# A change to a kernel

A Trainium2 kernel in Tile. Each change is traced through the code before it is run; then its result is given, and at the end why.

## The inputs

From the reference program:

~~~python
kernel_name = 'mk_cond_resid_d2_seqx_r4_6b2098'
_drawn_inputs = setup_inputs
def setup_inputs(seed: int=0):
    np.random.seed(seed)
    _w = jnp.asarray
    def _rec_inputs():
        import jax
        import jax.numpy as jnp
        _rk = jax.random.key(seed)
        x = -0.0003929 + 0.9999 * jax.random.normal(jax.random.fold_in(_rk, 1), (128, 64, 256), jnp.float32)
        _lenS = 64 - jax.random.randint(jax.random.fold_in(_rk, 7), (128,), 0, max(1, 64 // 4) + 1, jnp.int32)
        _lenS2 = 64 - jax.random.randint(jax.random.fold_in(_rk, 8), (128,), 0, max(1, 64 // 4) + 1, jnp.int32)
        itok_B_0_2 = jax.random.randint(jax.random.fold_in(_rk, 11), (128,), 0, 3, jnp.int32)
        condB_zX = jax.random.uniform(jax.random.fold_in(_rk, 12), (128,), jnp.float32, 0.0, 0.983423)
        condB_zY = jax.random.uniform(jax.random.fold_in(_rk, 13), (128,), jnp.float32, 0.0, 0.979075)
        condB_zR = jax.random.uniform(jax.random.fold_in(_rk, 14), (128,), jnp.float32, 0.0, 0.9968)
        return (x, itok_B_0_2, condB_zX, condB_zY, condB_zR)
    x, itok_B_0_2, condB_zX, condB_zY, condB_zR = _rec_inputs()
    def _L0_cond_setup():
        import jax, jax.numpy as jnp
        import numpy as np
        B, S, D, F, E = (8, 512, 256, 1024, 5)
        def _dense(x, wi_, wo_):
            return jax.nn.relu(x @ wi_) @ wo_
        key = jax.random.key(seed)
        ks = jax.random.split(key, 9)
        sc = 0.02
        return {'hidden_states': jax.random.normal(ks[0], (B, S, D), jnp.float32), 'type_label': jax.random.randint(ks[1], (B,), 0, E, jnp.int32), 'wi': jax.random.normal(ks[2], (E, D, F), jnp.float32) * sc, 'wo': jax.random.normal(ks[3], (E, F, D), jnp.float32) * sc, 'swi': jax.random.normal(ks[4], (2, D, F), jnp.float32) * sc, 'swo': jax.random.normal(ks[5], (2, F, D), jnp.float32) * sc, 'g1': jax.random.normal(ks[6], (3 * D, D), jnp.float32) * sc, 'g2': jax.random.normal(ks[7], (D, 3), jnp.float32) * sc}
    _L0_cond_all = _L0_cond_setup()
    _L0_cond_in = {k: v for k, v in _L0_cond_all.items() if k in ('wi', 'wo', 'swi', 'swo', 'g1', 'g2')}
    del _L0_cond_all
    def _L1_cond_setup():
        import jax, jax.numpy as jnp
        import numpy as np
        key = jax.random.key(seed)
        k1, k2, k3, k4 = jax.random.split(key, 4)
        B, H, W = (64, 256, 256)
        return {'y': jax.random.uniform(k1, (B, H, W), dtype=jnp.float32), 'zX': jax.random.uniform(k2, (B, 1), dtype=jnp.float32), 'zY': jax.random.uniform(k3, (B, 1), dtype=jnp.float32), 'zR': jax.random.uniform(k4, (B, 1), dtype=jnp.float32), 'dx': 1, 'dy': 1}
    _L1_cond_all = _L1_cond_setup()
    _L1_cond_in = {k: v for k, v in _L1_cond_all.items() if k in ()}
    del _L1_cond_all
    return {'x': x, 'itok_B_0_2': itok_B_0_2, 'condB_zX': condB_zX, 'condB_zY': condB_zY, 'condB_zR': condB_zR, 'L0_cond_wi': _L0_cond_in['wi'], 'L0_cond_wo': _L0_cond_in['wo'], 'L0_cond_swi': _L0_cond_in['swi'], 'L0_cond_swo': _L0_cond_in['swo'], 'L0_cond_g1': _L0_cond_in['g1'], 'L0_cond_g2': _L0_cond_in['g2']}
def setup_inputs(seed=0):
    import zlib
    import numpy as np
    out = dict(_drawn_inputs(seed))
    spreads = {}
    factors = {'L0_cond_g1': 8.0, 'L0_cond_g2': 8.0}
    for name, (base, spread) in spreads.items():
        noise = np.random.default_rng([zlib.crc32(name.encode()), seed]).standard_normal(out[name].shape)
        drawn = base * np.exp(spread * noise) if base else spread * noise
        out[name] = jnp.asarray(drawn.astype(out[name].dtype))
    for name, factor in factors.items():
        out[name] = (out[name] * factor).astype(out[name].dtype)
    return out
~~~

## The kernel

This version passes the check below. Parts that the changes do not touch are left out, as marked.

~~~python
from contextlib import ExitStack
import concourse.bass as bass
import concourse.tile as tile
from concourse import mybir
from concourse._compat import with_exitstack
from concourse.masks import make_identity
F32 = mybir.dt.float32
F32R = mybir.dt.float32r
I32 = mybir.dt.int32
AF = mybir.ActivationFunctionType
ALU = mybir.AluOpType
AX = mybir.AxisListType
SP = mybir.EngineType.SP
P = 128
B, S, D, F = 128, 64, 256, 1024
NE = 5
NF = F // P
NQ = NF // 2
NB = 4
NU = B // NB + NE * (NB - 1) // NB
NSLOT = NU * NB
NBIG = (B // NB - NE + 2) // 2
NSURE = B // NB + 1 - 2 * NBIG
GROUPS = [(2 * NB * g, 2 * NB) for g in range(NBIG)] + [(u * NB, NB) for u in range(2 * NBIG, NU)]
NG = len(GROUPS)
NRUN = NBIG + NSURE
ST = 4
NT = S // ST
NP = NT // 2
N = ST * B
# ... lines 31 to 33 left out
B11, B21, B22, T1, T2, T3, T4 = range(7)
@with_exitstack
def cond_resid_kernel(ctx: ExitStack, tc: tile.TileContext, xg, xs, xn, itok, z, we, ws, g1, g2, out):
    nc = tc.nc
    const = ctx.enter_context(tc.tile_pool(name="const", bufs=1))
    wpool = ctx.enter_context(tc.tile_pool(name="wpool", bufs=1))
    win = ctx.enter_context(tc.tile_pool(name="win", bufs=2))
    pool4 = ctx.enter_context(tc.tile_pool(name="pool4", bufs=25))
    small = ctx.enter_context(tc.tile_pool(name="small", bufs=16))
    opool = ctx.enter_context(tc.tile_pool(name="opool", bufs=4))
    ppool = ctx.enter_context(tc.tile_pool(name="ppool", bufs=6, space=bass.MemoryType.PSUM))
    pseed = ctx.enter_context(tc.tile_pool(name="pseed", bufs=2, space=bass.MemoryType.PSUM))
    dram = ctx.enter_context(tc.tile_pool(name="dram", bufs=1, space=bass.MemoryType.DRAM))
    eo_d = dram.tile([NSLOT * NT, ST * D], F32, name="eo_d")
    wi_d = [dram.tile([P, 2, 7, P], F32, name=f"wi_d{i}") for i in range(2 * NQ)]
    def psum(name):
        return ppool.tile([P, 512], F32, tag="ps", name=name)
    def seeded(name):
        return pseed.tile([P, 512], F32, tag="pb", name=name)
    def slot4(name, dtype=F32R):
        return pool4.tile([P, 2, 512], dtype, tag="t4", name=name)
    def slot2(name, dtype=F32):
        return small.tile([P, 512], dtype, tag="s2", name=name)
    def mm(out_ap, lhsT, rhs, start, stop):
        tc.keep_in_program_order(
            nc.tensor.matmul(out_ap, lhsT=lhsT, rhs=rhs, start=start, stop=stop, skip_group_check=True)
        )
    class Ordered:
        on = False
# ... lines 63 to 70 left out
    vec, act, gps = (Ordered(engine) for engine in (nc.vector, nc.scalar, nc.gpsimd))
    def in_order(on):
        Ordered.on = on
    def dma(dst, src):
        tc.keep_in_program_order(nc.sync.dma_start(dst, src))
    def split(dst_hi, dst_lo, src, lo_eng):
        act.activation(dst_hi, src, AF.Copy)
        lo_eng.tensor_tensor(dst_lo, src, dst_hi.bitcast(F32), ALU.subtract)
    wsr, wop, wip = {}, {}, {}
    def load_ws(u, c0=0, c1=512):
        if u not in wsr:
            wsr[u] = slot4(f"wsr{u}", F32)
        e, q = divmod(u, NQ)
        dma(wsr[u][:, :, c0:c1], ws[e, :, 2 * q : 2 * q + 2, c0:c1])
    def split_wo(u):
        wop[u] = wpool.tile([P, 2, 2, D], F32R, name=f"wo{u}")
        split(wop[u][:, :, 0, :], wop[u][:, :, 1, :], wsr[u][:, :, 256:512], vec)
    wsum = {}
    def sum_wi(u, eng):
        r = wsr[u]
        s = wsum[u] = slot2(f"wsum{u}")
        s1, s2, s3, s4 = (s[:, i * P : (i + 1) * P] for i in range(4))
        a11, a12, a21, a22 = (r[:, i, j * P : (j + 1) * P] for i in range(2) for j in range(2))
        eng.tensor_tensor(s1, a21, a22, ALU.add)
        eng.tensor_tensor(s2, s1, a11, ALU.subtract)
        eng.tensor_tensor(s3, a11, a21, ALU.subtract)
        eng.tensor_tensor(s4, a12, s2, ALU.subtract)
    def split_wi(u):
        r = wsr[u]
        w = win.tile([P, 2, 7, P], F32R, tag="w", name=f"wi{u}")
        a22, s = r[:, 1, P : 2 * P], wsum.pop(u)
        for b0, b1, src in ((A11, A22, r[:, 0, 0:256]), (A22, S1, a22), (S1, S4 + 1, s)):
            dst = w[:, :, b0:b1, :].rearrange("p h b c -> p h (b c)")
            split(dst[:, 0, :], dst[:, 1, :], src, vec)
        wip[u] = w
    def keep_wi(u):
        dma(wi_d[u], wip[u].bitcast(F32))
    def load_wi(n, q):
        u = (n % 2) * NQ + q
        w = win.tile([P, 2, 7, P], F32R, tag="w", name=f"wi{n}_{q}")
        dma(w.bitcast(F32), wi_d[u])
        wip[n * NQ + q] = w
    xraw, xop, xsum = {}, {}, {}
    def load_x(p, order=((0, 0), (1, 0), (0, 1), (1, 1))):
        for k, l in order:
            xraw[p, k, l] = slot2(f"xr{p}_{k}{l}")
            dma(xraw[p, k, l], xs[2 * p + l, :, k, :])
    def sum_x(p, i, eng):
        b11, b12, b21, b22 = (xraw[p, k, l] for k in range(2) for l in range(2))
        if i == T1:
            xsum[p, T1] = slot2(f"xt{p}_1")
            eng.tensor_tensor(xsum[p, T1], b12, b11, ALU.subtract)
        elif i == T2:
            xsum[p, T2] = slot2(f"xt{p}_2")
            eng.tensor_tensor(xsum[p, T2], b22, xsum[p, T1], ALU.subtract)
        elif i == T3:
            xsum[p, T3] = slot2(f"xt{p}_3")
            eng.tensor_tensor(xsum[p, T3], b22, b12, ALU.subtract)
        else:
            xsum[p, T4] = slot2(f"xt{p}_4")
            eng.tensor_tensor(xsum[p, T4], b21, xsum[p, T2], ALU.subtract)
    def split_x(p, i, eng):
        src = {B11: (0, 0), B21: (1, 0), B22: (1, 1)}
        src = xraw[(p,) + src[i]] if i in src else xsum[p, i]
        x = xop[p, i] = slot4(f"x{p}_{i}")
        split(x[:, 0, :], x[:, 1, :], src, eng)
    load_x(0, ((0, 0),))
    load_ws(0, 0, 256)
    load_x(0, ((1, 0),))
# ... lines 140 to 145 stand in the diff
    for i in range(2):
        pw = seeded(f"pm_idle{i}")
        for _ in range(NWARM // 2):
            mm(pw, idle[:, :P], idle, True, True)
    it_i = const.tile([P, 1], I32, name="it_i")
    nc.gpsimd.dma_start(it_i, itok)
    zt = const.tile([P, 3], F32, name="zt")
    g1t = opool.tile([P, ST + 2, D], F32, tag="yb", name="g1t")
    g2t = const.tile([P, 2, 3], F32, name="g2t")
    ident = const.tile([P, P], F32, name="ident")
    tab = const.tile([1, NSLOT + NU + 1], I32, name="tab")
    gidx = const.tile([P, NT], I32, name="gidx")
    gone = const.tile([P, 1], I32, name="gone")
    def order_batches():
        make_identity(nc, ident)
        tri = const.tile([P, P], F32, name="tri")
        gps.memset(tri, 1.0)
        gps.affine_select(
            out=tri, in_=tri, compare_op=ALU.is_gt, fill=0.0, base=0, pattern=[[1, P]], channel_multiplier=-1
        )
        ones = const.tile([P, P], F32, name="ones")
        gps.memset(ones, 1.0)
        io_i = const.tile([P, NSLOT], I32, name="io_i")
        gps.iota(io_i, pattern=[[1, NSLOT]], base=0, channel_multiplier=0)
# ... lines 170 to 172 left out
        gps.iota(bc_i, pattern=[[0, 1]], base=0, channel_multiplier=1)
# ... lines 174 to 181 left out
        pm = psum("pm_cnt")
        mm(pm[:, 0:NE], tri, oh, True, True)
        mm(pm[:, NE : 2 * NE], ones, oh, True, True)
# ... lines 185 to 187 left out
        vec.tensor_scalar(cnt, pm[:, NE : 2 * NE], float(NB - 1), None, ALU.add)
# ... lines 189 to 210 left out
        slot = const.tile([P, 1], F32, name="slot")
        vec.tensor_reduce(slot, rank, AX.X, ALU.add)
        gf = const.tile([P, NT], F32, name="gf")
        slot16 = const.tile([P, 1], F32, name="slot16")
        vec.tensor_scalar(slot16, slot, float(NT), None, ALU.mult)
        vec.tensor_scalar(gf, io[:, :NT], slot16, None, ALU.add)
        vec.tensor_copy(gidx, gf)
        vec.tensor_scalar(gone, gf[:, 0:1], float(ST), None, ALU.mult)
# ... lines 219 to 221 left out
        pm3 = psum("pm_perm")
        mm(pm3[0:1, 0:NSLOT], bc, own, True, True)
        vec.memset(tab, 0)
        vec.tensor_copy(tab[:, 0:NSLOT], pm3[0:1, 0:NSLOT])
        first = io[0:1, :].rearrange("p (g j) -> p g j", j=NB)[:, :, 0:1].rearrange("p g j -> p (g j)")
        ge = [const.tile([1, NU], F32, name=f"ge{i}") for i in range(2)]
        gt = const.tile([1, NU], F32, name="gt")
        vec.tensor_scalar(ge[0], first, base[0:1, 1:2], None, ALU.is_ge)
        vec.tensor_scalar(ge[1], first, base[0:1, NE : NE + 1], float(NE - 1), ALU.is_lt, ALU.mult)
        for e in range(2, NE):
            vec.tensor_scalar(gt, first, base[0:1, e : e + 1], None, ALU.is_ge)
            vec.tensor_add(ge[0], ge[0], gt)
        for e in range(NE + 1, 2 * NE):
            vec.tensor_scalar(gt, first, base[0:1, e : e + 1], None, ALU.is_ge)
# ... lines 236 to 238 left out
    def clear_spare():
        zero = pool4.tile([P, ST * D], F32, tag="t4", name="zero")
        vec.memset(zero, 0.0)
        r0, r1 = GROUPS[NRUN][0] * NT, NSLOT * NT
        for r in range(r0, r1, P):
            n = min(P, r1 - r)
            dma(eo_d[r : r + n, :], zero[:n, :])
# ... lines 246 to 249 left out
    def load_group_x(g):
        skip = "the table's entries are bounded on the chip"
        s0, n = GROUPS[g]
        xr = group_tile(g, [P, n, 2 * S], F32, f"gxr{g}")
        gval[g] = nc.values_load(
            tab[0:1, NSLOT + s0 // NB : NSLOT + s0 // NB + 1], engines=(SP,), min_val=0, max_val=NE - 1,
            skip_runtime_bounds_check_because=skip,
        )
        for j0 in range(0, n, NB):
            _, vals = nc.values_load_multi_w_load_instructions(
                tab[0:1, s0 + j0 : s0 + j0 + NB], engines=(SP,), min_val=0, max_val=B - 1,
                skip_runtime_bounds_check_because=skip,
            )
            for j in range(NB):
                dma(xr[:, j0 + j, :], xg[bass.ds(vals[j], 1), :, :].rearrange("o p k -> p (o k)"))
        gxr[g] = xr
    def load_group_w(g):
        for h in range(NQ):
            r = slot4(f"gwr{g}_{h}", F32)
            dma(r, we[bass.ds(gval[g], 1), :, 2 * h : 2 * h + 2, :].rearrange("o p f c -> p (o f) c"))
# ... lines 270 to 273 left out
    def load_first_group():
        load_group_x(0)
        for f in range(NF):
            graw[0, f] = slot2(f"gwr0_{f}")
            dma(graw[0, f], we[bass.ds(gval[0], 1), :, f, :].rearrange("o p c -> p (o c)"))
    def split_group_x(g):
        hi = group_tile(g, [P, 2, GROUPS[g][1], S], F32R, f"gxh{g}")
        lo = group_tile(g, [P, 2, GROUPS[g][1], S], F32R, f"gxl{g}")
        src = gxr.pop(g).rearrange("p j (k s) -> p k j s", k=2)
        act.activation(hi, src, AF.Copy)
        gps.tensor_tensor(lo, src, hi.bitcast(F32), ALU.subtract)
        gx[g] = (hi.rearrange("p k j s -> p k (j s)"), lo.rearrange("p k j s -> p k (j s)"))
    def split_group_w(g, f):
        w = slot4(f"gw{g}_{f}")
        split(w[:, 0, :], w[:, 1, :], graw[g, f], vec)
        gw[g, f] = w
    eot, yb, sh = {}, {}, {}
    wgt = const.tile([P, 3], F32, name="wgt")
    cz = const.tile([P, 3], F32, name="cz")
    gate_in = {}
    def gather(dst, src, idx):
        nc.gpsimd.indirect_dma_start(
            out=dst, out_offset=None, in_=src, in_offset=bass.IndirectOffsetOnAxis(ap=idx, axis=0)
        )
    def load_eo(t):
        eot[t] = pool4.tile([P, ST * D], F32, tag="t4", name=f"eo{t}")
        gather(eot[t], eo_d[:, :], gidx[:, t : t + 1])
    def load_y(t):
        yb[t] = opool.tile([P, ST + 2, D], F32, tag="yb", name=f"yb{t}")
        dma(yb[t][:, 2:, :], xn[:, t * ST : (t + 1) * ST, :])
    def load_gate():
        eog = small.tile([P, D], F32, tag="s2", name="eog")
        gather(eog, eo_d.rearrange("r (s d) -> (r s) d", d=D)[:, :], gone)
        gate_in["eo"] = eog
    def gate_shared():
        g = gate_in["s"] = small.tile([P, 4, P], F32, tag="s2", name="gis")
        pt = psum("pt_s")
        for i in range(4):
            tc.keep_in_program_order(
                nc.tensor.transpose(
                    pt[:, i * P : (i + 1) * P], sh[0, i // 2][:, 0, (i % 2) * P : (i % 2 + 1) * P], ident
# ... lines 315 to 317 left out
    def gate_expert():
        g = gate_in["e"] = small.tile([P, 2, P], F32, tag="s2", name="gie")
        pt = psum("pt_e")
# ... lines 321 to 325 left out
    def gate_hidden():
        gh = gate_in["h"] = small.tile([P, 2, P], F32, tag="s2", name="gh")
        ph = psum("pgh")
        src = [gate_in["e"][:, i, :] for i in range(2)] + [gate_in["s"][:, i, :] for i in range(4)]
        for m in range(2):
            for i in range(6):
                mm(ph[:, m * P : (m + 1) * P], g1t[:, i, m * P : (m + 1) * P], src[i], i == 0, i == 5)
        vec.tensor_scalar(gh.rearrange("p m c -> p (m c)"), ph[:, 0 : 2 * P], 0.0, None, ALU.max)
    def gate_weights():
        pl = psum("pl")
        for m in range(2):
            mm(pl[:, 0:3], gate_in["h"][:, m, :], g2t[:, m, :], m == 0, m == 1)
# ... lines 338 to 341 left out
        vec.tensor_scalar(nmx, nmx, -1.0, None, ALU.mult)
        act.activation(lg, lg, AF.Exp, bias=nmx)
        sm = const.tile([P, 1], F32, name="sm")
        vec.tensor_reduce(sm, lg, AX.X, ALU.add)
        vec.reciprocal(sm, sm)
        vec.tensor_scalar(wgt, lg, sm, None, ALU.mult)
    def step_factors():
        vec.tensor_add(cz[:, 0:1], zt[:, 0:1], zt[:, 1:2])
        vec.tensor_scalar(cz[:, 0:1], cz[:, 0:1], -2.0, 1.0, ALU.mult, ALU.add)
        vec.tensor_add(cz[:, 0:1], cz[:, 0:1], zt[:, 2:3])
        vec.tensor_scalar(cz[:, 1:2], zt[:, 2:3], -1.0, None, ALU.mult)
        vec.tensor_scalar(cz[:, 2:3], zt[:, 1:2], 2.0, None, ALU.mult)
    def add_y(t, src, j, rows):
        y = yb[t][:, 2 + rows[0] : 2 + rows[-1] + 1, :]
        vec.scalar_tensor_tensor(y, src, wgt[:, j : j + 1], y, ALU.mult, ALU.add)
    def start_y(t, half):
        e = eot[t].rearrange("p (s d) -> p s d", d=D)
        add_y(t, e[:, 2 * half : 2 * half + 2, :], 0, (2 * half, 2 * half + 1))
    def halo(t):
        if t == 0:
            act.activation(yb[0][:, 1:2, :], yb[0][:, 3:4, :], AF.Copy)
        else:
            act.activation(yb[t][:, 0:2, :], yb[t - 1][:, ST : ST + 2, :], AF.Copy)
    dif = {}
    def half_rows(t, half):
# ... lines 367 to 392 stand in the diff
    def begin_row(r):
        c = yb[NT - 1][:, r, :]
        a, q, zy[r] = (end_tile(f"end_{n}{r}") for n in "aqz")
# ... lines 396 to 403 stand in the diff
        vec.scalar_tensor_tensor(q, a, zt[:, 0:1], q, ALU.mult, ALU.add)
        if r == ST:
            part[r + 1] = end_tile("end_p")
            act.activation(part[r + 1], c, AF.Copy, scale=cz[:, 2:3])
        part[r] = q
        if r <= ST:
            gps.tensor_add(q, q, zy[r - 1])
    def end_row(r, queue):
        if r <= ST:
            gps.tensor_add(part[r], part[r], zy[r + 1])
        queue.dma_start(out[:, ST * (NT - 1) + r - 2, :], part[r])
    ha, hb, accs, late = {}, {}, {}, []
    def product(dst, w, i, x, start, stop):
        for j, (wp, xp) in enumerate(((0, 0), (0, 1), (1, 0))):
            mm(dst, w[:, wp, i, :], x[:, xp, :], start and j == 0, stop and j == 2)
    def hidden(store, key, src):
        h = slot4(f"h{key[0]}_{key[1]}{'ab'[store is hb]}")
        act.activation(h[:, 0, :], src, AF.Relu)
        vec.scalar_tensor_tensor(h[:, 1, :], src, 0.0, h[:, 0, :].bitcast(F32), ALU.max, ALU.subtract)
        store[key] = h
    def run(work):
        for w in work:
            w()
    def finish_late():
        run(late)
        late.clear()
    def unit(n, q, gaps, hooks):
        p, e = divmod(n, 2)
        w = wip.pop(n * NQ + q)
        f = 2 * q
        pa = psum(f"pa{n}_{q}")
        pb = seeded(f"pb{n}_{q}")
        product(pa, w, A11, xop[p, B11], True, False)
        act.activation(pb, pa, AF.Copy)
        finish_late()
        run(gaps[0])
        run(hooks[0])
        product(pb, w, S2, xop[p, T2], False, False)
        product(pa, w, A12, xop[p, B21], False, True)
        u2 = slot2(f"u2_{n}_{q}")
        act.activation(u2, pb, AF.Copy)
        hidden(ha, (n, f), pa)
        run(gaps[1])
        run(hooks[1])
        product(pb, w, S3, xop[p, T3], False, False)
        pd = psum(f"pd{n}_{q}")
        product(pd, w, S1, xop[p, T1], True, False)
        u3 = slot2(f"u3_{n}_{q}")
        act.activation(u3, pb, AF.Copy)
        c22 = slot2(f"c22_{n}_{q}")
        vec.tensor_tensor(c22, pd, u3, ALU.add)
        run(gaps[2])
        run(hooks[2])
        product(pb, w, A22, xop[p, T4], False, True)
        product(pd, w, S4, xop[p, B22], False, True)
        hidden(hb, (n, f + 1), c22)
        hidden(ha, (n, f + 1), pb)
# ... lines 461 to 496 stand in the diff
        def one(f):
            key = n, l, i
            if key not in accs:
                accs[key] = ppool.tile([P, 2, D], F32, tag="ps", name=f"acc{n}_{l}{i}")
            h, wo = store[n, f], wop[e * NQ + f // 2][:, f % 2, :, :]
            cols = slice(i * P, (i + 1) * P)
            if wide and n == 2 * NP - 1:
                for j in range(2):
                    mm(accs[key][:, 0, :], h[:, 0, cols], wo[:, j, :], f == 0 and j == 0, False)
            elif wide:
                mm(accs[key], h[:, 0, cols], wo, f == 0, False)
            else:
                mm(accs[key][:, 0, :], h[:, 1, cols], wo[:, 0, :], False, f == NF - 1)
                if f == NF - 1:
                    evacuate(n, l, i)
# ... lines 512 to 517 stand in the diff
    def evacuate(n, l, i):
        p, e = divmod(n, 2)
        t = 2 * p + l
        acc = accs.pop((n, l, i))
        if p == 0:
            if (t, e) not in sh:
                sh[t, e] = pool4.tile([P, ST, D], F32, tag="t4", name=f"sh{t}_{e}")
            o = sh[t, e][:, i, :]
            act.activation(o, acc[:, 0, :], AF.Copy)
            vec.tensor_add(o, acc[:, 1, :], o)
        else:
            for half in (0,) if n == 2 * NP - 1 else (1, 0):
                add_y(t, acc[:, half, :], 1 + e, (i, i))
    def shared_item(n, before, bg):
# ... lines 532 to 574 stand in the diff
        begin_row(ST + 1)
        end_row(ST + 1, nc.sync)
        end_row(ST, nc.scalar)
    hbuf, gacc, total = {}, {}, []
    def up(g, f):
        w, (xh, xl), cols = gw[g, f], gx[g], GROUPS[g][1] * S
        ps = (seeded if f % 2 and cols == 512 else psum)(f"up{g}_{f}")
        todo = [(k, wp, xx) for k in range(2) for wp, xx in ((0, xh), (0, xl), (1, xh))]
        for i, (k, wp, xx) in enumerate(todo):
            mm(ps[:, :cols], w[:, wp, k * P : (k + 1) * P], xx[:, k, :], i == 0, i == len(todo) - 1)
        hi = slot2(f"gh{g}_{f}", F32R)
        lo = slot2(f"gl{g}_{f}", F32R) if cols == 512 else hi[:, 256:512]
        act.activation(hi[:, :cols], ps[:, :cols], AF.Relu)
        vec.scalar_tensor_tensor(
            lo[:, :cols], ps[:, :cols], 0.0, hi[:, :cols].bitcast(F32), ALU.max, ALU.subtract
        )
        hbuf[g, f] = hi, lo
    def down(g, fs):
        w = [gw.pop((g, f)) for f in fs]
        m = GROUPS[g][1] * S // P
        h = [hbuf.pop((g, f)) for f in fs]
        if fs[0] == 0:
            gacc[g] = [ppool.tile([P, 2, D], F32, tag="ps", name=f"gacc{g}_{i}") for i in range(m)]
        for i in range(m):
            for j, f in enumerate(fs):
                mm(gacc[g][i], h[j][0][:, i * P : (i + 1) * P], w[j][:, :, 256:512], f == 0, False)
        for i in range(m):
            for j, f in enumerate(fs):
                mm(gacc[g][i][:, 0, :], h[j][1][:, i * P : (i + 1) * P], w[j][:, 0, 256:512], False, f == NF - 1)
            if fs[-1] == NF - 1:
                store_group(g, i)
        if fs[-1] == NF - 1:
            del gacc[g]
    def store_group(g, i):
        acc = gacc[g][i]
        o = small.tile([P, D], F32, tag="s2", name=f"ge{g}_{i}")
        if g < NRUN - 1:
            act.activation(o, acc[:, 0, :], AF.Copy)
            vec.tensor_add(o, acc[:, 1, :], o)
        else:
            both = small.tile([P, 2, D], F32, tag="s2", name=f"gb{g}_{i}")
            act.activation(both, acc, AF.Copy)
            gps.tensor_add(o, both[:, 0, :], both[:, 1, :])
        r0 = GROUPS[g][0] * S + i * P
        rows = eo_d.rearrange("r (s d) -> (r s) d", d=D)[r0 : r0 + P, :]
        dma(rows, o)
    def ahead(g, f):
        if g >= NRUN:
            return
        if f == 0:
            if g == NRUN - 3:
                slots = nc.values_load(
                    tab[0:1, NSLOT + NU : NSLOT + NU + 1], min_val=0, max_val=NSLOT,
                    skip_runtime_bounds_check_because="the table's entries are bounded on the chip",
                )
                total.append(slots)
            if g + 1 < NRUN:
# ... lines 632 to 637 stand in the diff
            if f == 4:
                split_group_x(g + 1)
            split_group_w(g + 1, f)
        elif f < 7:
            if f < 4:
                sum_x(1, T1 + f, gps)
            split_x(1, (B11, B21, T2, T3, T1, T4, B22)[f], vec)
    def stream(g0, g1):
        steps = [(g, tuple(range(f, f + LAG))) for g in range(g0, g1) for f in range(0, NF, LAG)]
        for i in range(len(steps) + 1):
            if i < len(steps):
                for f in steps[i][1]:
                    ahead(steps[i][0], f)
                    up(steps[i][0], f)
            if i >= 1:
                down(*steps[i - 1])
# ... lines 654 to 683 stand in the diff
        (3, 0): [load_first_group],
        (NQ, 0): [lambda: split_group_x(0)] + [lambda f=f: split_group_w(0, f) for f in range(FIRST)],
# ... lines 686 to 694 stand in the diff
            split_group_x(g)
            for f in range(NF):
                split_group_w(g, f)
            stream(g, g + 1)
    def ahead_w(n):
        return {
            (q, 3): [lambda m=n + (q + 2) // NQ, r=(q + 2) % NQ: load_wi(m, r)]
            for q in range(NQ)
            if n * NQ + q + 2 < 2 * NP * NQ
        }
    def join(*parts):
        bg = {}
        for part in parts:
# ... lines 708 to 793 stand in the diff
    import numpy as np
    from concourse.bass_utils import run_bass_kernel_spmd
    x = np.asarray(x)
    def weights(wi, wo):
        wi, wo = np.asarray(wi), np.asarray(wo)
        e = wi.shape[0]
        a = wi.reshape(e, 2, P, NF, P).transpose(0, 2, 3, 1, 4).reshape(e, P, NF, 2 * P)
        b = wo.reshape(e, NF, P, D).transpose(0, 2, 1, 3)
        return np.ascontiguousarray(np.concatenate([a, b], axis=-1))
    arrays = {
        "xg": np.ascontiguousarray(x.reshape(B, S, 2, P).transpose(0, 3, 2, 1)).reshape(B, P, 2 * S),
        "xs": np.ascontiguousarray(x.reshape(B, NT, ST, 2, P).transpose(1, 4, 3, 2, 0)).reshape(NT, P, 2, ST * B),
        "xn": np.ascontiguousarray(x),
        "itok": np.ascontiguousarray(np.asarray(itok_B_0_2).reshape(B, 1)),
        "z": np.ascontiguousarray(np.stack([np.asarray(v) for v in (condB_zX, condB_zY, condB_zR)], axis=1)),
        "we": weights(L0_cond_wi, L0_cond_wo),
        "ws": weights(L0_cond_swi, L0_cond_swo),
        "g1": np.ascontiguousarray(np.asarray(L0_cond_g1).reshape(6, P, D).transpose(1, 0, 2)),
        "g2": np.ascontiguousarray(np.asarray(L0_cond_g2).reshape(2, P, 3).transpose(1, 0, 2)),
    }
    nc = bacc.Bacc("TRN2", target_bir_lowering=False, num_devices=1)
    args = [
        nc.dram_tensor(f"{n}_in", a.shape, mybir.dt.from_np(a.dtype), kind="ExternalInput").ap()
        for n, a in arrays.items()
    ]
    args.append(nc.dram_tensor("y_out", (B, S, D), F32, kind="ExternalOutput").ap())
# ... lines 820 to 823 left out
~~~

## The check

Each version is built for the chip and then run in the instruction-level simulator with its race detector on. The run must end, and the outputs must be finite and agree with the reference within bounds. A version can fail by a data race, a semaphore race, a deadlock, NaN or inf, wrong values, a read of memory that it has not written, or a refusal by the build. The simulator fills memory that was never written with NaN and refuses most reads of bytes that still belong to an earlier tile. Tile gives a tile its slot at its first write; tiles of one tag take their slots in the order in which the code first writes them, while other ready work may be reordered; a deadlock over slots is found when the kernel is built. The race detector takes semaphore waits and drains, with what follows from them, as order. Queue order serves between TensorE's matmuls and transposes, except in the row-tile case below; on another engine it does not order a compute instruction's write after an earlier compute instruction's read, whatever the distance. It also counts as data races, when nothing orders them, two engines on one PSUM bank and 32-partition quadrant, reads included; two matmuls from different row tiles of one tiling mode into one bank and quadrant; and two Pool instructions in which different Q7 cores both read or both write the same 16 partitions, the cores being counted from each operand's start partition. A wait on an engine's compute instruction covers its earlier compute instructions. Most reads of SBUF or PSUM bytes last written under another tensor's name are refused, padding included.

## Change 1, to the kernel above

~~~diff
--- before.py
+++ after.py
@@ -140,6 +140,7 @@
     load_x(0, ((0, 1), (1, 1)))
     load_ws(0, 256, 512)
     load_ws(1)
+    load_ws(2)
     in_order(True)
     idle = small.tile([P, 512], mybir.dt.bfloat16, tag="s2", name="idle")
     vec.memset(idle, 0.0)
@@ -367,26 +368,42 @@
         if t == 0:
             return (2, 2) if half == 0 else (4, 1)
         return (1 + 2 * half, 2)
-    def diffuse_a(t, half):
+    def edges(dst, c, eng):
+        if eng is act:
+            act.activation(dst[..., 0 : D : D - 1], c[..., 1 : D - 1 : D - 3], AF.Copy, scale=2.0)
+        else:
+            eng.tensor_scalar(dst[..., 0 : D : D - 1], c[..., 1 : D - 1 : D - 3], 2.0, None, ALU.mult)
+    def diffuse_a(t, half, edge=None):
         y = yb[t]
         r0, n = half_rows(t, half)
         c = y[:, r0 : r0 + n, :]
         a, b, q = (small.tile([P, 2, D], F32, tag="s2", name=f"l{k}{t}_{r0}") for k in "abq")
-        dif[t, half] = a, b, q
+        dif[t, half] = a[:, :n, :], b[:, :n, :], q[:, :n, :], c
         gps.tensor_tensor(a[:, :n, 1 : D - 1], c[:, :, 0 : D - 2], c[:, :, 2:D], ALU.add)
-        gps.tensor_scalar(a[:, :n, 0 : D : D - 1], c[:, :, 1 : D - 1 : D - 3], 2.0, None, ALU.mult)
-        gps.tensor_tensor(
-            b[:, :n, :], y[:, r0 - 1 : r0 - 1 + n, :], y[:, r0 + 1 : r0 + 1 + n, :], ALU.add
-        )
+        edges(a[:, :n, :], c, edge or gps)
+        gps.tensor_tensor(b[:, :n, :], y[:, r0 - 1 : r0 - 1 + n, :], y[:, r0 + 1 : r0 + 1 + n, :], ALU.add)
         act.activation(q[:, :n, :], c, AF.Identity, bias=cz[:, 0:1], scale=cz[:, 1:2])
-    def diffuse_b(t, half):
+    def diffuse_b(t, half, step):
+        a, b, q, c = dif[t, half]
+        if step == 0:
+            vec.tensor_mul(q, q, c)
+        elif step == 1:
+            vec.scalar_tensor_tensor(q, a, zt[:, 0:1], q, ALU.mult, ALU.add)
+        else:
+            vec.scalar_tensor_tensor(q, b, zt[:, 1:2], q, ALU.mult, ALU.add)
+            diffuse_end(t, half)
+    def diffuse_end(t, half):
+        a, b, q, c = dif.pop((t, half))
         r0, n = half_rows(t, half)
-        a, b, q = dif.pop((t, half))
-        vec.tensor_mul(q[:, :n, :], q[:, :n, :], yb[t][:, r0 : r0 + n, :])
-        vec.scalar_tensor_tensor(q[:, :n, :], a[:, :n, :], zt[:, 0:1], q[:, :n, :], ALU.mult, ALU.add)
-        vec.scalar_tensor_tensor(q[:, :n, :], b[:, :n, :], zt[:, 1:2], q[:, :n, :], ALU.mult, ALU.add)
         s0 = ST * t + r0 - 2
-        dma(out[:, s0 : s0 + n, :], q[:, :n, :])
+        dma(out[:, s0 : s0 + n, :], q)
+    def diffuse_b_shared(t, half):
+        a, b, q, c = dif[t, half]
+        vec.tensor_mul(q, q, c)
+        for v, j in ((a, 0), (b, 1)):
+            act.activation(v, v, AF.Copy, scale=zt[:, j : j + 1])
+            gps.tensor_add(q, q, v)
+        diffuse_end(t, half)
     part, zy = {}, {}
     def end_tile(name):
         return small.tile([P, D], F32, tag="s2", name=name)
@@ -396,8 +413,8 @@
         last = r == ST + 1
         act.activation(q, c, AF.Identity, bias=cz[:, 0:1], scale=cz[:, 1:2])
         act.activation(zy[r], c, AF.Copy, scale=zt[:, 1:2])
-        (vec if last else gps).tensor_tensor(a[:, 1 : D - 1], c[:, 0 : D - 2], c[:, 2:D], ALU.add)
-        gps.tensor_scalar(a[:, 0 : D : D - 1], c[:, 1 : D - 1 : D - 3], 2.0, None, ALU.mult)
+        vec.tensor_tensor(a[:, 1 : D - 1], c[:, 0 : D - 2], c[:, 2:D], ALU.add)
+        edges(a, c, act)
         vec.tensor_mul(q, q, c)
         if last:
             vec.tensor_add(q, q, part[r])
@@ -461,36 +478,44 @@
         vec.tensor_tensor(pd, pd, u2, ALU.add)
         late.append(lambda: hidden(hb, (n, f), pd))
         run(hooks[3])
-    def plain_unit():
-        r = wsr[0]
-        w = slot4("wi_plain").rearrange("p h c -> p (h c)").rearrange("p (h f k c) -> p h f k c", h=2, f=2, k=2)
+    def plain_units():
         x12 = slot4("x12")
-        dst = [w[:, h, :, :, :].rearrange("p f k c -> p f (k c)") for h in range(2)]
+        w = []
+        def weights(u):
+            w.append(slot4(f"wi_plain{u}").rearrange("p h c -> p (h c)").rearrange("p (h f c) -> p h f c", h=2, f=2))
+            split(w[u][:, 0, :, :], w[u][:, 1, :, :], wsr[u][:, :, 0:256], vec)
+        def tile(u, l):
+            x = (xop[0, B11], xop[0, B21]) if l == 0 else (x12, xop[0, B22])
+            ps = [psum(f"pu{u}{l}{f}") for f in range(2)]
+            for k in range(2):
+                for j, (wp, xp) in enumerate(((0, 0), (0, 1), (1, 0))):
+                    for f in range(2):
+                        mm(
+                            ps[f], w[u][:, wp, f, k * P : (k + 1) * P], x[k][:, xp, :], k + j == 0, k == 1 and j == 2
+                        )
+            return [lambda f=f: hidden((ha, hb)[l], (0, 2 * u + f), ps[f]) for f in range(2)]
         split_x(0, B11, vec)
-        split(dst[0], dst[1], r[:, :, 0:256], vec)
+        weights(0)
         split_x(0, B21, vec)
         split(x12[:, 0, :], x12[:, 1, :], xraw[0, 0, 1], vec)
         split_x(0, B22, vec)
+        weights(1)
+        run(tile(0, 0))
+        split_wo(0)
+        run(tile(0, 1))
         for i in (T1, T2, T3, T4):
-            sum_x(0, i, gps)
-        split_wo(0)
-        sum_wi(1, vec)
-        x = {(0, 0): xop[0, B11], (1, 0): xop[0, B21], (0, 1): x12, (1, 1): xop[0, B22]}
-        for l in range(2):
-            ps = [psum(f"pu{l}{f}") for f in range(2)]
-            for k in range(2):
-                for j, (wp, xp) in enumerate(((0, 0), (0, 1), (1, 0))):
-                    for f in range(2):
-                        mm(ps[f], w[:, wp, f, k, :], x[k, l][:, xp, :], k + j == 0, k == 1 and j == 2)
-            for f in range(2):
-                if l == 0:
-                    hidden(ha, (0, f), ps[f])
-                else:
-                    late.append(lambda f=f, ps=ps: hidden(hb, (0, f), ps[f]))
-            if l == 0:
-                split_wi(1)
-                keep_wi(1)
-                split_x(0, T2, vec)
+            sum_x(0, i, vec)
+        wide, narrow = tile_a(0, 0)
+        run(tile(1, 0))
+        run(wide)
+        split_wo(1)
+        sum_wi(2, vec)
+        split_wi(2)
+        keep_wi(2)
+        split_x(0, T2, vec)
+        split_x(0, T3, vec)
+        run(tile(1, 1))
+        run(narrow)
     def row_work(n, l, i, fs, wide):
         p, e = divmod(n, 2)
         store = (ha, hb)[l]
@@ -512,6 +537,8 @@
         return [lambda f=f: one(f) for f in fs]
     def tile_a(n, q):
         fs = (2 * q, 2 * q + 1)
+        if n == 2 * NP - 1:
+            return [[w for f in fs for i in range(ST) for w in row_work(n, 0, i, (f,), wide)] for wide in (True, False)]
         return [[w for i in range(ST) for w in row_work(n, 0, i, fs, wide)] for wide in (True, False)]
     def tile_b(n, rows, fs=range(NF)):
         return [[w for i in rows for w in row_work(n, 1, i, fs, wide)] for wide in (True, False)]
@@ -532,43 +559,52 @@
         last, first = n == 2 * NP - 1, n == 0
         for q in range(NQ):
             hooks = [bg.get((q, j), []) for j in range(4)]
-            if q == 0:
+            if first and q < 2:
+                gaps = None
+            elif q == 0:
                 wide, narrow = before
                 gaps = [wide[: len(wide) // 2], wide[len(wide) // 2 :], narrow]
             else:
                 wide, narrow = tile_a(n, q - 1)
                 gaps = [wide[:5], wide[5:], narrow]
             if first and q == 0:
-                plain_unit()
-            else:
+                plain_units()
+            elif not first or q > 1:
                 unit(n, q, gaps, hooks)
         wide, narrow = tile_a(n, NQ - 1)
+        if last:
+            finish_late()
+            run(wide)
+            run(narrow)
+            end_rows(n)
+            return None
         run(row_work(n, 1, 0, range(NF - 2), True))
         finish_late()
         run(wide)
         run(narrow)
         run(bg.get((NQ, 0), []))
         rest = row_work(n, 1, 0, (NF - 2, NF - 1), True)
-        if last:
-            end_rows(n, rest)
-            return None
         w1, _ = tile_b(n, (1,))
         run(rest + w1 + tile_b(n, (0, 1))[1])
         run(bg.get((NQ, 1), []))
         return tile_b(n, (2, 3))
-    def end_rows(n, rest):
+    def end_rows(n):
         t = NT - 1
-        halo(t)
+        zy[0] = end_tile("end_z0")
         for half in range(2):
-            diffuse_a(t - 1, half)
-        zy[0] = end_tile("end_z0")
+            diffuse_a(t - 1, half, act)
+            if half == 0:
+                halo(t)
         act.activation(zy[0], yb[t][:, 0, :], AF.Copy, scale=zt[:, 1:2])
+        diffuse_b(t - 1, 0, 0)
+        diffuse_b(t - 1, 0, 1)
         for i in range(ST):
             wide, narrow = tile_b(n, (i,))
-            run(rest if i == 0 else wide)
+            run(wide)
             run(narrow)
-            if i < 2:
-                diffuse_b(t - 1, i)
+            if i == 0:
+                diffuse_b(t - 1, 0, 2)
+                diffuse_b_shared(t - 1, 1)
             begin_row(i + 1)
             if i > 0:
                 end_row(i, nc.sync)
@@ -632,6 +668,9 @@
                 load_group(g + 1)
             if g == NRUN - 2:
                 load_x(1)
+            if g == NRUN - 1:
+                load_wi(2, 0)
+                load_wi(2, 1)
         if g == 0 and f + FIRST < NF:
             split_group_w(0, f + FIRST)
         if g + 1 < NRUN:
@@ -654,30 +693,31 @@
     FIRST = 4
     def prepare(u):
         return [lambda: sum_wi(u, gps), lambda: split_wo(u), lambda: split_wi(u), lambda: keep_wi(u)]
-    def first_again():
-        sum_wi(0, gps)
-        split_wi(0)
-        keep_wi(0)
-        wip.pop(0)
+    def again(u):
+        sum_wi(u, gps)
+        split_wi(u)
+        keep_wi(u)
+        wip.pop(u)
     ordering = order_batches()
     def order():
         next(ordering, None)
     bg = {
-        (1, 0): [lambda: split_x(0, T3, vec), lambda: load_ws(2)],
-        (1, 1): [lambda: split_x(0, T1, vec), lambda: split_x(0, T4, vec), lambda: in_order(False)],
-        (1, 2): [lambda: split_wo(1), lambda: load_ws(3)] + prepare(2),
-        (1, 3): [order, first_again],
-        (2, 0): [lambda: load_ws(4)],
-        (2, 2): [order] + prepare(3),
-        (3, 0): [lambda: load_ws(5)],
-        (3, 2): [order] + prepare(4),
+        (2, 0): [lambda: split_x(0, T1, vec), lambda: load_ws(3)],
+        (2, 1): [lambda: split_x(0, T4, vec), lambda: split_wo(2)],
+        (2, 2): prepare(3),
+        (2, 3): [order, lambda: load_ws(4)],
+        (3, 0): [lambda: again(0), lambda: load_ws(5)],
+        (3, 2): prepare(4),
+        (NQ, 0): [order],
     }
     left = shared_item(0, ([], []), bg)
     bg = {
         (0, 0): [lambda: load_ws(6)],
         (0, 2): prepare(5),
         (1, 0): [lambda: load_ws(7)],
+        (1, 1): [order],
         (1, 2): prepare(6),
+        (1, 3): [lambda: again(1)],
         (2, 0): [clear_spare, lambda: dma(g1t, g1), lambda: dma(g2t, g2)],
         (2, 1): [lambda: dma(zt, z)],
         (2, 2): prepare(7),
@@ -686,9 +726,8 @@
     }
     wide, narrow = shared_item(1, left, bg)
     run(wide + narrow)
+    in_order(False)
     stream(0, NRUN)
-    load_wi(2, 0)
-    load_wi(2, 1)
     for g in range(NRUN, NG):
         with tc.If(total[0] > GROUPS[g][0]):
             load_group(g)
@@ -708,86 +747,97 @@
             for k, v in part.items():
                 bg.setdefault(k, []).extend(v)
         return bg
-    def next_x(p):
+    def next_x(p, late_sums=False):
         if p == NP:
             return {}
         s = {i: [lambda i=i: sum_x(p, i, gps)] for i in (T1, T2, T3, T4)}
         x = {i: [lambda i=i: split_x(p, i, gps if i in (B11, B21, B22) else vec)] for i in range(7)}
+        if late_sums:
+            return {
+                (1, 0): [lambda: load_x(p)],
+                (2, 1): s[T1] + s[T2],
+                (2, 2): s[T3],
+                (2, 3): s[T4] + x[B11],
+                (3, 0): x[T2],
+                (3, 1): x[B21] + x[T3],
+                (3, 2): x[T1],
+                (3, 3): x[T4],
+                (NQ, 0): x[B22],
+            }
         return {
-            (0, 2): [lambda: load_x(p)],
-            (1, 1): s[T1],
-            (1, 2): s[T2],
-            (2, 0): s[T3] + x[B11],
-            (2, 1): s[T4] + x[B21],
-            (2, 2): x[T2],
+            (1, 0): [lambda: load_x(p)],
+            (2, 0): s[T1] + s[T2],
+            (2, 1): s[T3],
+            (2, 2): s[T4] + x[B11],
+            (2, 3): x[T2] + x[B21],
             (3, 0): x[T3],
             (3, 1): x[T1],
             (3, 2): x[T4],
-            (NQ, 0): x[B22],
+            (3, 3): x[B22],
         }
-    def diffusion(t, q):
-        return {
-            (q, 0): [lambda: halo(t)] + [lambda: diffuse_a(t, 0)],
-            (q, 1): [lambda: diffuse_a(t, 1)],
-            (q, 2): [lambda: diffuse_b(t, 0)],
-            (q, 3): [lambda: diffuse_b(t, 1)],
-        }
+    def at(k, *work):
+        return {divmod(k, 4): list(work)}
+    def diffusion(t, k, halves=(0, 1)):
+        parts = []
+        for j, half in enumerate(halves):
+            i = k + 3 * j
+            if half == 0:
+                parts.append(at(i, lambda: halo(t)))
+            parts.append(at(i, lambda half=half: diffuse_a(t, half)))
+            for step in range(3):
+                parts.append(at(i + 2 + step, lambda half=half, step=step: diffuse_b(t, half, step)))
+        return join(*parts)
+    def starts(t, k, apart=1):
+        return join(*(at(k + apart * half, lambda half=half: start_y(t, half)) for half in range(2)))
+    def scale_shared(t, j):
+        act.activation(sh[t, j], sh[t, j], AF.Copy, scale=wgt[:, 1 + j : 2 + j])
+    def add_shared(t, j):
+        gps.tensor_add(yb[t][:, 2:, :], yb[t][:, 2:, :], sh[t, j])
+    in_order(True)
     left = [], []
     for p in range(1, NP):
         ta, tb = 2 * p, 2 * p + 1
         for e in range(2):
             n = 2 * p + e
             parts = [ahead_w(n)]
-            if e == 0:
-                starts = {
-                    (0, 0): [lambda: load_y(ta), lambda: load_y(tb), lambda: load_eo(ta), lambda: load_eo(tb)],
-                    (2, 1): [lambda: start_y(ta, 0)],
-                    (2, 2): [lambda: start_y(ta, 1)],
-                    (3, 1): [lambda: start_y(tb, 0)],
-                    (3, 2): [lambda: start_y(tb, 1)],
-                }
-                if p == 1:
-                    load_gate()
-                    starts = {
-                        (0, 0): [lambda: load_y(ta), lambda: load_y(tb), lambda: load_eo(ta), lambda: load_eo(tb)],
-                        (0, 1): [gate_shared],
-                        (1, 0): [step_factors],
-                        (2, 2): [gate_expert],
-                        (3, 1): [gate_hidden],
-                        (3, 2): [gate_weights],
-                        (3, 3): [lambda t=t, h=h: start_y(t, h) for t in (ta, tb) for h in range(2)],
-                    }
-                else:
-                    parts.append(diffusion(ta - 2, 1))
-                parts.append(starts)
+            loads = {t: [lambda t=t: load_y(t), lambda t=t: load_eo(t)] for t in (ta, tb)}
+            if n == 2:
+                load_gate()
+                parts.append(at(0, *loads[ta], *loads[tb]))
+                parts.append(at(1, gate_shared))
+                parts.append(at(4, step_factors))
+                parts.append(at(10, gate_expert))
+                parts.append(at(13, gate_hidden))
+                parts.append(at(14, gate_weights))
+                parts.append(starts(ta, 15, 0))
+                parts.append(starts(tb, 16, 0))
+            elif n == 3:
+                for i in range(4):
+                    parts.append(at(i, lambda i=i: scale_shared(i // 2, i % 2)))
+                parts.append(at(3, *(lambda t=t: load_y(t) for t in range(2)), *(lambda t=t: load_eo(t) for t in range(2))))
+                for i in range(4):
+                    parts.append(at(4 + i, lambda i=i: add_shared(i // 2, i % 2)))
+                parts.append(starts(0, 7))
+                parts.append(starts(1, 9))
+                parts.append(diffusion(0, 10))
+                parts.append(next_x(2, True))
+            elif n == 4:
+                parts.append(at(0, *loads[ta]))
+                parts.append(diffusion(1, 1))
+                parts.append(at(6, *loads[tb]))
+                parts.append(diffusion(2, 7))
+                parts.append(starts(ta, 14))
+                parts.append(starts(tb, 16, 0))
+            elif e == 0:
+                parts.append(at(0, *loads[ta], *loads[tb]))
+                parts.append(diffusion(ta - 2, 2))
+                parts.append(starts(ta, 10))
+                parts.append(starts(tb, 13))
             else:
+                parts.append(diffusion(ta - 1, 2))
                 parts.append(next_x(p + 1))
-                if p == 1:
-                    def scale(t, j):
-                        act.activation(sh[t, j], sh[t, j], AF.Copy, scale=wgt[:, 1 + j : 2 + j])
-                    def sums(t, j):
-                        gps.tensor_add(yb[t][:, 2:, :], yb[t][:, 2:, :], sh[t, j])
-                    parts.append(
-                        {
-                            (0, 0): [lambda: load_y(0), lambda: load_y(1), lambda: scale(0, 0)],
-                            (0, 1): [lambda: scale(0, 1)],
-                            (0, 2): [lambda: load_eo(0), lambda: load_eo(1), lambda: scale(1, 0)],
-                            (0, 3): [lambda: scale(1, 1)],
-                            (1, 0): [lambda: sums(0, 0)],
-                            (1, 1): [lambda: sums(0, 1), lambda: start_y(0, 0)],
-                            (1, 2): [lambda: sums(1, 0), lambda: start_y(0, 1)],
-                            (1, 3): [lambda: sums(1, 1), lambda: start_y(1, 0)],
-                            (2, 0): [lambda: start_y(1, 1), lambda: halo(0), lambda: diffuse_a(0, 0)],
-                            (2, 1): [lambda: diffuse_a(0, 1)],
-                            (2, 2): [lambda: diffuse_b(0, 0)],
-                            (2, 3): [lambda: diffuse_b(0, 1)],
-                        }
-                    )
-                    parts.append(diffusion(1, 3))
-                else:
-                    parts.append(diffusion(ta - 1, 1))
             if n == 2 * NP - 1:
-                parts.append({(2, 3): [lambda: halo(ta), lambda: in_order(True)]})
+                parts.append(at(12, lambda: halo(ta)))
             left = shared_item(n, left, join(*parts))
 def kernel(x, itok_B_0_2, condB_zX, condB_zY, condB_zR, L0_cond_wi, L0_cond_wo, L0_cond_swi, L0_cond_swo, L0_cond_g1, L0_cond_g2):
     import concourse.bacc as bacc
~~~

### Trace

1. Diff in order.
- `load_ws(2)` moves up: one more tile of tag `t4` (25 slots).
- `edges`, `diffuse_a/b/end`, `diffuse_b_shared`: same tiles of tag `s2` (16 slots), work cut into steps, some moved to ScalarE or Pool.
- `begin_row`: the sum on VectorE, the edges on ScalarE.
- `plain_units`: units 0 and 1 plain, with `wi_plain0/1`, `x12`, psum pairs, and `tile_a(0, 0)` inside.
- `tile_a`, `shared_item`, `end_rows`: new orders for the last item.
- `ahead`: `load_wi(2, 0/1)` inside the stream.
- `again(u)`, new hook tables, `in_order(False)` only before the stream, `in_order(True)` before the main loop.

2. Constants: NU = 35, NSLOT = 140, NBIG = 14, NRUN = 19, NQ = 4, NF = 8, NT = 16, NP = 8. Keys from `divmod(k, 4)` run from (0,0) to (4,1), and (4,0) is (NQ,0).

3. `plain_units` indices. `w` gets entry u before `w[u]` is used. `slot4` holds 1024 elements = h2 × f2 × c256, and `wsr[u][:, :, 0:256]` has shape f2 × 256. The lhsT slice `k * P : (k + 1) * P` takes chunk k. For l=0, x is ((0,0),(1,0)); for l=1 it is (`x12` = xraw 0,0,1; B22 = 1,1). Start is k+j==0 and stop k==1, j==2, once per f. Both tiles and both operands are written before the first matmul: `weights(1)` stands before `tile(1, 0)`, `split_wo(0)` before `run(wide)`.

4. Can PSUM tag `ps` (6) run out with matmuls in order? After `tile(1, 0)` is evacuated, `run(wide)` takes 4 accumulators; `tile(1, 1)` takes 2: 6. It is evacuated at once by `run(...)`. In `unit(0, 2)`: 4 + pa, then 4 + pd. At the next unit: 4 + late pd + pa = 6, then `finish_late()`. Closed by the count.

5. `order` now runs at (2,3), (NQ,0) and item 1's (1,1): three calls, as before. At (2,3) the load is 4 + late pd = 5, as at the old (1,3). At (NQ,0) only one accumulator is open. At (1,1) it is 4 + pm3 = 5. The yields are in left-out lines; the segment order is unchanged. `tab` is complete before `load_first_group` at item 1's (3,0).

6. `t4` in item 0, in code order, since the engines stay ordered. After `plain_units`: ws 3, x 5 (B11, B21, B22, T2, T3), ha 2, hb 4 = 14; the peak inside is ws 3 + x 4 + plain 1 + T2, T3 + ha 4 + hb 4 = 18. Unit 2 peaks at 18, unit 3 at 19. In item 1, unit 0: ws1, ws5, ws6, x 7, hb 8, sh 2, ha 1 = 21. All below 25. `wsr[1]` is held until `again(1)`, which this count includes.

7. Tag `w` has 2 slots. wi2 in A, wi3 in B; `again(0)` at (3,0) takes A, whose reader unit 2 is over; its `keep_wi` frees A for wi4 at (3,2). wi5 takes B, wi6 takes A at (1,2). `again(1)` at (1,3) needs B while unit q=1 owns it: the unit's last read, `product(pd, w, S4, ...)`, stands before `run(hooks[3])`. Closed. wi7 then takes B after its store. `wi_d[0..7]` are each stored once, `wi_d[1]` before `load_wi(2, 1)`.

8. First uses in item 0: T1 split at (2,0) before S1·T1; T4 at (2,1) before A22·T4; T2, T3 in `plain_units`. `wop[1]` precedes `tile_a(0, 1)`; `wop[2]` at (2,1) precedes `tile_a(0, 2)`; `wop[3]` comes at (2,2). `load_ws(3)` precedes `prepare(3)`, 4 and 5 likewise. No read is ahead of its write.

9. The seeded banks: `product(pb, ..., False, False)` after a ScalarE write needs the bits set. The Trainium skill, on PSUM, says only TensorE changes them and a matmul write sets them. The `pm_idle` loops still write 512 columns of both `pb` tiles, and every later start in that tag is 512 wide.

10. Does tag `yb` (4) deadlock with ordered engines? Item 3 k=3: g1t was last read at item 2 k=13, so yb2, 3, 0, 1 fill it. Item 4 k=0: `load_y(4)` waits for yb0, whose last reader is `halo(1)` at k=1 on ScalarE. Nothing that ScalarE needs before it is a later sync DMA, so it runs. k=6: `load_y(5)` waits for yb1 until `halo(2)` at k=7; the weights for that unit were loaded earlier, and half 1's step 0 is at k=6. Item 6: `load_y(7)` waits for `halo(4)` at k=2, the same shape. The last item loads no y. No cycle.

11. `s2` (16) in the main loop. Item 3 at k=10: xraw 4, T1, T2, dif 3, u2, u3, c22, then T3 = 13. At k=13: xraw 2, T 3, dif 6, u2 = 12. Item 5 k=6: dif 6, xraw 4, 3 = 13. The end: dif 6, zy 1, rows 3 + 3 = 13. Below 16. `t4` in item 2: x 7, sh 4, eo 2, ha+hb 9 = 22; item 3 with both x sets stays near 20.

12. Is each y final when diffused? t=0: shared adds at 4, 5, starts at 7, 8, halo at 10. t=1: adds 6, 7, starts 9, 10, diffused in item 4. t=2: its l=0 rows close in item 3. t=3: rows 2 and 3 close in item 4's first unit, diffused in item 5. After that t=4 in item 6, ... t=12 in item 14, t=13 in item 15. `end_rows` does 14 and 15. No hook of item 15 lies past k=15 (diffusion ends at k=9, halo(14) at 12), so the early return drops nothing.

13. The gate: `gate_expert` at k=10 has 4 + pd + pt_e = 6, `gate_weights` at 14 has 4 + pd + pl = 6. `wgt` precedes every `start_y`, scale and `add_y` evacuation.

14. Last item: `tile_a` goes by f then i; start holds at f==0, j==0; narrow f==7 evacuates after all wide ones. `tile_b(n, (i,))` now covers f=0..7 for row 0 too, replacing the removed early part and `rest`. `finish_late()` precedes the hb reads.

15. `edges`: columns 0, 255 from 1, 254, factor 2.0, legal on ScalarE and Pool in SBUF. `diffuse_b_shared` scales a and b in place, both fully written by then, and ends with its DMA. `[...]` indexing on access patterns is new; no printed line shows it refused.

16. Forecast: no fault found. The riskiest new accesses are the ordered `yb` loads, closed by `halo(t)` depending on no later sync DMA, and `again(1)`, closed by the unit's products before `run(hooks[3])`. A pass is expected, with slot deadlock the leading residual risk.

Verdict before the run: it passes the check (chance of passing: 88 in 100).

### Result

The version passed the check. It also gave the right result on a Trainium2 chip.

## Why change 1 passed

A near version deadlocked:

~~~text
DeadlockException: Deadlock detected!
Tile pa0_2_273 (needed by I-275, InstMatmult from kernel.py::59) is waiting for a slot of tag 'ps' of pool 'ppool' (bufs=6); all of that tag's slots are held by acc0_00_217, acc0_01_220, acc0_02_223, acc0_03_226, pu110_251, pu111_252.
If the tiles on a line above must be live at the same time, raise bufs= for their tag or give some of them another tag.
  line 870, in kernel: with tile.TileContext(nc) as tc:
~~~

From that version to this one:

~~~diff
--- before.py
+++ after.py
@@ -515,5 +515,5 @@
         split_x(0, T2, vec)
         split_x(0, T3, vec)
-        late.extend(tile(1, 1))
+        run(tile(1, 1))
         run(narrow)
     def row_work(n, l, i, fs, wide):
~~~

PSUM tag `ps` has `bufs=6`. Inside `plain_units`, `run(wide)` opens four accumulators, which stay live until f = 7, and `tile(1, 1)` then writes two more tiles. That makes six. `run(tile(1, 1))` issues both `hidden` evacuations at once, so two slots are free when the next unit starts.

The order inside `unit` makes this necessary: `product(pa, w, A11, xop[p, B11], True, False)` stands before `finish_late()`. Anything still in `late` therefore holds its slot while `pa` is first written. One late `pd` fits (4 + 1 + 1 = 6); two late tiles do not (4 + 2 + 1 = 7).

The near version differs only in `late.extend(tile(1, 1))`. Its message names this count: `pa0_2_273` waits, and the holders are `acc0_00_217`, `acc0_01_220`, `acc0_02_223`, `acc0_03_226`, `pu110_251` and `pu111_252`. The last two would be read by the `hidden` calls that come only after the waiting matmul. `keep_in_program_order` and the rule that a tag's tiles are first written in code order leave no way round. The deciding rule comes from the code and the message. The deadlock is found in the build, so that version has no program to reach a chip.

The trace in hindsight. The forecast was right. Step 4 decided it: "4 accumulators; `tile(1, 1)` takes 2: 6. It is evacuated at once by `run(...)`", and its next-unit count of 4 + late `pd` + `pa` = 6 is exactly the margin that the near version overruns. Step 16 named the `yb` loads and `again(1)` as riskiest, while the near fault lay in step 4's tag. Step 5 rested on left-out yields of `order_batches`, and step 11's "near 20" was an estimate. The pass settles both as far as slots and order go, and also the `[...]` indexing left open in step 15.

To carry over. When work that evacuates PSUM tiles may be deferred to a list, count the tag's slots at the next first write that stands before the list is run, with long-lived accumulators included.
